# A change to a kernel

A Trainium2 kernel in Tile for eight cores. Each change is traced through the code before it is run; then its result is given, and at the end why.

## The inputs

From the reference program:

~~~python
kernel_name = 'mk_conv_preact_d2_conv_nhwc128_6dbc7b'
~~~

The reference program's inputs, by name, type and shape, before any split over the cores:

~~~text
x: bfloat16 [1, 256, 256, 128]
L0_conv_mask: bfloat16 [1, 256, 256]
L0_conv_gamma: bfloat16 [128]
L0_conv_beta: bfloat16 [128]
L0_conv_Wq: bfloat16 [128, 256]
L0_conv_Wk: bfloat16 [128, 256]
L0_conv_Wv: bfloat16 [128, 256]
L0_conv_Wb: bfloat16 [128, 4]
L0_conv_Wu: bfloat16 [128, 256]
L0_conv_bu: bfloat16 [256]
L0_conv_Wo: bfloat16 [256, 128]
L0_conv_bo: bfloat16 [128]
L1_conv_w_in: bfloat16 [512, 128]
L1_conv_conv_w: bfloat16 [256, 1, 3, 3]
L1_conv_conv_b: bfloat16 [256]
L1_conv_x_proj_w: bfloat16 [4, 40, 256]
L1_conv_dt_w: bfloat16 [4, 256, 8]
L1_conv_dt_b: bfloat16 [4, 256]
L1_conv_A_logs: bfloat16 [1024, 16]
L1_conv_Ds: bfloat16 [1024]
L1_conv_ln_w: bfloat16 [256]
L1_conv_ln_b: bfloat16 [256]
L1_conv_w_out: bfloat16 [128, 256]
~~~

## The kernel

This version passes the check below. Parts that the changes do not touch are left out, as marked.

~~~python
import numpy as np
import concourse.bass as bass
from concourse import mybir
from concourse.kernels.custom_comms import mesh
bf = mybir.dt.bfloat16
f32 = mybir.dt.float32
i32 = mybir.dt.int32
OP = mybir.AluOpType
AF = mybir.ActivationFunctionType
AX = mybir.AxisListType
GROUPS = [list(range(8))]
PSUM = bass.MemoryType.PSUM
DRAM = bass.MemoryType.DRAM
def input_shard_spec():
    k8 = ("core_a", "core_b", "hbm")
    k4 = ("core_a", "core_b")
    return {
        "x": (None, k8, None, None),
        "L1_conv_x_proj_w": (k4, None, None),
        "L1_conv_dt_w": (k4, "hbm", None),
        "L1_conv_dt_b": (k4, "hbm"),
        "L1_conv_A_logs": (k8, None),
        "L1_conv_Ds": (k8,),
    }
def tile_plan():
# ... lines 26 to 31 left out
    tiles = [[] for _ in range(8)]
    for n, (a, b, turned) in enumerate(quads):
        t0 = (a, 15 - b) if turned else (a, b)
        A, B = t0
# ... lines 36 to 38 left out
    return tiles
def seen_as(j, k):
    if j < 28:
        gray = (0, 1, 3, 2)
        return (j // 4) * 4 + gray[gray[j % 4] ^ k]
    if j < 30:
        return 28 + ((j - 28) ^ (k >> 1))
    return 30 + ((j - 30) ^ ((k & 1) ^ (k >> 1)))
def kernel(tc, ins, outs):
# ... lines 48 to 52 left out
    tiles = tile_plan()
# ... lines 54 to 68 left out
        for j, (A, B) in enumerate(tiles[r]):
            own_np[r, 3 * j : 3 * j + 3] = [16 * (B % 8), 16 * A, B // 8]
    own_d = nc.inline_tensor(own_np, name="own_table")
    xg = nc.dram_tensor("xg", [128, 256, 2, 128], bf)
    pb_all = nc.dram_tensor("pb_all", [8, 4, 8192], bf)
    ys = nc.dram_tensor("ys", [128, 8, 8192], bf)
    yr = nc.dram_tensor("yr", [128, 8, 8192], bf)
    xod = nc.dram_tensor("xod", [128, 4, 2048], bf)
    dg = [nc.dram_tensor(f"dg{i}", [4, 32 * 8208], bf) for i in range(2)]
    x_in = ins["x"]
    W = {n[3:] if n.startswith("L0_") else n[8:]: a for n, a in ins.items() if n != "x"}
    V, S, P, T = nc.vector, nc.scalar, nc.gpsimd, nc.tensor
    with tc.tile_pool(name="const", bufs=1) as cp, tc.tile_pool(name="l1c", bufs=1) as kp:
        identf = cp.tile([128, 128], f32, name="identf")
        nc.sync.dma_start(identf[:], eye_d[:, :])
        ident = cp.tile([128, 128], bf, name="ident")
        V.tensor_copy(ident[:], identf[:])
        grp = cp.tile([128, 128], f32, name="grp")
        nc.sync.dma_start(grp[:], grp_d[:, :])
        mhalf = cp.tile([128, 64], f32, name="mhalf")
        V.memset(mhalf[:], -0.5)
        ones = cp.tile([128, 128], bf, name="ones")
        V.memset(ones[:], 1.0)
        onesf = cp.tile([128, 128], f32, name="onesf")
        V.memset(onesf[:], 1.0)
        ones256 = cp.tile([128, 128], bf, name="ones256")
        V.memset(ones256[:], 1.0 / 256.0)
        epsc = cp.tile([128, 1], f32, name="epsc")
        V.memset(epsc[:], 1e-5)
        r2 = cp.tile([128, 1], f32, name="r2")
        b2 = cp.tile([128, 1], f32, name="b2")
        def group_norm_affine(pool, psum, blocks, rt, bt, eps, tag):
            gram = psum.tile([128, 512], f32, name="gram", tag="gram")
            n = len(blocks)
            for i, blk in enumerate(blocks):
                T.matmul(gram[:, 0:128], blk, blk, start=(i == 0), stop=(i == n - 1))
            gsum = psum.tile([128, 512], f32, name="gsum", tag="gsum")
            for i, blk in enumerate(blocks):
                T.matmul(gsum[:, 0:1], blk, ones[:, 0:1], start=(i == 0), stop=(i == n - 1))
            st = pool.tile([128, 2], f32, name="st" + tag)
            dg = pool.tile([128, 128], f32, name="dg" + tag)
            V.tensor_copy(st[:, 0:1], gsum[:, 0:1])
            V.tensor_tensor(dg[:], gram[:, 0:128], identf[:], OP.mult)
            V.reduce_sum(st[:, 1:2], dg[:], axis=AX.X)
            sg = pool.tile([128, 8, 2], f32, name="sg" + tag)
            mesh.tile_mesh_allgather_device(tc, sg[:], st[:], "R p f -> S p R f", replica_groups=GROUPS)
            tot = pool.tile([128, 2], f32, name="tot" + tag)
            V.reduce_sum(tot[:], sg[:].rearrange("p r f -> p f r"), axis=AX.X)
            mps = psum.tile([128, 512], f32, name="mps", tag="gsum")
            T.matmul(mps[:, 0:2], grp[:], tot[:], start=True, stop=True)
            mv = pool.tile([128, 2], f32, name="mv" + tag)
            V.tensor_copy(mv[:], mps[:, 0:2])
            sq = pool.tile([128, 1], f32, name="sq" + tag)
            V.tensor_tensor(sq[:], mv[:, 0:1], mv[:, 0:1], OP.mult)
            va = pool.tile([128, 1], f32, name="va" + tag)
            V.tensor_tensor(va[:], mv[:, 1:2], sq[:], OP.subtract)
            vb = pool.tile([128, 1], f32, name="vb" + tag)
            V.tensor_scalar(vb[:], va[:], 0.0, eps, OP.max, OP.add)
            P.tensor_tensor(rt[:], vb[:], mhalf[:, 0:1], OP.pow)
            V.scalar_tensor_tensor(bt[:], mv[:, 0:1], -1.0, rt[:], OP.mult, OP.mult)
        sel = kp.tile([128, 4, 128], bf, name="sel")
        wc = kp.tile([128, 9, 256], bf, name="wc")
        wx = kp.tile([128, 2, 96], bf, name="wx")
        dtw = kp.tile([8, 128], bf, name="dtw")
        sv = kp.tile([128, 8], f32, name="sv")
        negA = kp.tile([128, 16], f32, name="negA")
        dsd = kp.tile([128, 128], bf, name="dsd")
        wz = kp.tile([128, 256], bf, name="wz")
        wout = kp.tile([128, 2, 128], bf, name="wout")
        lnw = kp.tile([128, 4], f32, name="lnw")
        with tc.tile_pool(name="l0", bufs=1) as lp, tc.tile_pool(name="l0w", bufs=2) as wp:
            xt = lp.tile([128, 64, 128], bf, name="xt")
# ... lines 141 to 145 left out
            wq = lp.tile([128, 256], bf, name="wq")
            wk = lp.tile([128, 256], bf, name="wk")
            wv = lp.tile([128, 256], bf, name="wv")
            wu = lp.tile([128, 256], bf, name="wu")
            wb = lp.tile([128, 4], bf, name="wb")
            wo = lp.tile([128, 2, 128], bf, name="wo")
# ... lines 152 to 155 left out
            bo = lp.tile([1, 128], bf, name="bo")
            nc.scalar.dma_start(bo[:], W["conv_bo"].rearrange("(o c) -> o c", o=1))
            small = lp.tile([128, 4], bf, name="small")
# ... lines 159 to 161 left out
            smallf = lp.tile([128, 4], f32, name="smallf")
            V.tensor_copy(smallf[:], small[:])
            hbu = lp.tile([128, 2], f32, name="hbu")
            V.tensor_scalar(hbu[:], smallf[:, 2:4], 0.5, None, OP.mult)
            mfull = lp.tile([128, 2, 256], bf, name="mfull")
            nc.scalar.dma_start(mfull[:], W["conv_mask"][0].rearrange("(b p) v -> p b v", p=128))
            mown = lp.tile([32, 256], bf, name="mown")
# ... lines 169 to 171 left out
            r1 = lp.tile([128, 1], f32, name="r1")
            b1 = lp.tile([128, 1], f32, name="b1")
            xnT = lp.tile([128, 8192], bf, name="xnT")
            bias = lp.tile([128, 2, 4, 256], bf, name="bias")
            mT = lp.tile([128, 32, 2], f32, name="mT")
            x2 = lp.tile([128, 64, 128], bf, name="x2")
            with tc.tile_pool(name="l0pa", bufs=1, space=PSUM) as pa:
                group_norm_affine(lp, pa, [xt[:, i, :] for i in range(64)], r1, b1, 1e-5, "a")
                rb = lp.tile([128, 128], bf, name="rb")
                bb = lp.tile([128, 128], bf, name="bb")
                for src, dst in ((r1, rb), (b1, bb)):
                    rw = wp.tile([128, 128], f32, name="rw")
                    V.tensor_scalar(rw[:], onesf[:], src[:], None, OP.mult)
                    rp = pa.tile([128, 512], f32, name="rp", tag="gsum")
                    T.matmul(rp[:, 0:128], rw[:], identf[:], start=True, stop=True)
                    V.tensor_copy(dst[:], rp[:, 0:128])
                for b in range(2):
                    mp = pa.tile([128, 512], f32, name="mp", tag="gram")
                    T.matmul(mp[:, 0:32], mown[:, 128 * b : 128 * b + 128], ident[0:32, 0:32], start=True, stop=True)
                    V.tensor_copy(mT[:, :, b], mp[:, 0:32])
                st6 = lp.tile([128, 64, 6], f32, name="st6")
                mv = lp.tile([128, 64, 2], f32, name="mv")
                for q in range(8):
                    sl = slice(8 * q, 8 * q + 8)
                    x1 = wp.tile([128, 8, 128], bf, name="x1")
# ... lines 197 to 201 left out
                rs = lp.tile([128, 64], f32, name="rs")
                S.activation(rs[:], mv[:, :, 1], AF.Abs_reciprocal_sqrt, bias=epsc[:])
                nm = lp.tile([128, 64], f32, name="nm")
                V.scalar_tensor_tensor(nm[:], mv[:, :, 0], -1.0, rs[:], OP.mult, OP.mult)
                for q in range(16):
                    xn = wp.tile([128, 4, 128], bf, name="xn", bufs=3)
# ... lines 208 to 215 left out
                    tp = pa.tile([128, 512], bf, name="tp", tag="tp", bufs=2)
# ... lines 217 to 221 left out
                pbT = lp.tile([4, 8192], bf, name="pbT")
                for q in range(16):
                    pp = pa.tile([4, 512], f32, name="pp", tag="pp", bufs=2)
# ... lines 225 to 229 left out
                with (
                    tc.tile_pool(name="pre", bufs=1) as qp,
                    tc.tile_pool(name="prep", bufs=1, space=PSUM) as pq,
                ):
                    self32 = qp.tile([128, 512], f32, name="self32")
                    nc.sync.dma_start(self32[:], sel_d[bass.ds(kdir, 1), :, :].rearrange("o p f -> (o p) f"))
                    V.tensor_copy(sel[:].rearrange("p a b -> p (a b)"), self32[:])
                    wi = qp.tile([128, 2, 128], bf, name="wi")
                    cwt = qp.tile([128, 2, 9], bf, name="cwt")
                    cbt = qp.tile([128, 2], bf, name="cbt")
                    xpw = qp.tile([40, 2, 128], bf, name="xpw")
# ... lines 241 to 249 left out
                    cwv = qp.tile([128, 4, 18], f32, name="cwv")
# ... lines 251 to 259 left out
                    cws = qp.tile([128, 18], f32, name="cws")
                    nc.sync.dma_start(cws[:], cwv[:, bass.ds(kdir, 1), :].rearrange("p o t -> p (o t)"))
                    V.tensor_copy(sv[:, 0:2], cbt[:])
                    for hf in range(2):
                        for t in range(9):
                            ws = qp.tile([128, 128], bf, name="ws", bufs=2)
                            V.tensor_scalar(ws[:], wi[:, hf, :], cws[:, 9 * hf + t : 9 * hf + t + 1], None, OP.mult)
                            wps = pq.tile([128, 128], bf, name="wps", bufs=2)
# ... lines 268 to 270 left out
                    for hf in range(2):
                        xps = pq.tile([128, 128], bf, name="wps", bufs=2)
                        T.transpose(xps[:, 0:40], xpw[:, hf, :], ident[0:40, 0:40])
                        V.tensor_copy(wx[:, hf, 0:8], xps[:, 0:8])
                        V.tensor_copy(wx[:, hf, 48:64], xps[:, 8:24])
                        V.tensor_copy(wx[:, hf, 32:48], xps[:, 24:40])
                    dtl = qp.tile([128, 8], bf, name="dtl")
                    nc.sync.dma_start(dtl[:], W["dt_w"][0])
                    dps = pq.tile([128, 128], bf, name="wps", bufs=2)
                    T.transpose(dps[0:8, :], dtl[:], ident[:])
                    V.tensor_copy(dtw[:], dps[0:8, :])
                    sb_ = qp.tile([128, 8], bf, name="sb_")
# ... lines 283 to 289 left out
                    al = qp.tile([128, 16], bf, name="al")
                    nc.sync.dma_start(al[:], W["A_logs"][:, :])
                    ea = qp.tile([128, 16], f32, name="ea")
                    S.activation(ea[:], al[:], AF.Exp)
                    V.tensor_scalar(negA[:], ea[:], -1.0, None, OP.mult)
                    wzl = qp.tile([128, 2, 128], bf, name="wzl")
                    nc.sync.dma_start(wzl[:], W["w_in"][256:512, :].rearrange("(h d) c -> d h c", d=128))
                    wol = qp.tile([128, 256], bf, name="wol")
                    nc.sync.dma_start(wol[:], W["w_out"][:, :])
                    for hf in range(2):
                        zps = pq.tile([128, 128], bf, name="wps", bufs=2)
                        T.transpose(zps[:], wzl[:, hf, :], ident[:])
                        V.tensor_copy(wz[:, 128 * hf : 128 * hf + 128], zps[:])
                        ops_ = pq.tile([128, 128], bf, name="wps", bufs=2)
                        T.transpose(ops_[:], wol[:, 128 * hf : 128 * hf + 128], ident[:])
                        V.tensor_copy(wout[:, hf, :], ops_[:])
                pbs = lp.tile([128, 2, 4, 256], bf, name="pbs")
# ... lines 307 to 311 left out
                mb = lp.tile([128, 2, 256], f32, name="mb")
# ... lines 313 to 319 left out
            with (
                tc.tile_pool(name="l0pb", bufs=1, space=PSUM) as pb,
                tc.tile_pool(name="l0q", bufs=4) as rq,
                tc.tile_pool(name="l0r", bufs=3) as rp_,
            ):
                rows, units = {}, {}
                def project(row, kinds):
                    r = rows.setdefault(row, {})
                    xr = xnT[:, 256 * row : 256 * row + 256]
                    for kind, w in kinds:
                        pr = pb.tile([128, 2, 256], f32, name="pr", tag="pr", bufs=2)
                        for b in range(2):
                            if kind == "v":
                                T.matmul(pr[:, b, :], xr[:, 128 * b : 128 * b + 128], w[:], start=True, stop=True)
                            else:
                                T.matmul(pr[:, b, :], w[:, 128 * b : 128 * b + 128], xr, start=True, stop=True)
                        r["p" + kind] = pr
                def settle(row, kinds):
                    r = rows[row]
                    for kind in kinds:
                        pr = r.pop("p" + kind)
                        dst = rq.tile([128, 2, 256], bf, name=kind + "T")
# ... lines 342 to 351 left out
                def attend(m):
                    qb, r = m % 2, rows[m // 2]
                    sc = pb.tile([128, 4, 256], f32, name="sc", tag="sc", bufs=2)
# ... lines 355 to 366 left out
                def exps(m):
                    un = units[m]
                    un["ngm"] = rp_.tile([128, 4], f32, name="ngm")
                    V.tensor_reduce(un["ngm"][:], un["sc"][:], axis=AX.X, op=OP.max, negate=True)
                    un["E"] = rp_.tile([128, 4, 256], bf, name="E")
                    un["sm"] = rp_.tile([128, 4], f32, name="sm")
                    for h in range(4):
                        S.activation(
                            un["E"][:, h, :], un["sc"][:, h, :], AF.Exp, bias=un["ngm"][:, h : h + 1],
                            accum_out=un["sm"][:, h : h + 1],
                        )
                def normalise(m):
                    un = units[m]
                    ri = rp_.tile([128, 4], f32, name="ri")
                    V.reciprocal(ri[:], un["sm"][:])
                    un["En"] = rp_.tile([128, 4, 256], bf, name="En")
                    P.tensor_tensor(un["En"][:], un["E"][:], ri[:].unsqueeze(2).to_broadcast([128, 4, 256]), OP.mult)
                def turn(m):
                    un = units[m]
                    un["et"] = pb.tile([128, 8, 128], bf, name="et", tag="et", bufs=1)
                    for h in range(4):
                        for b in range(2):
                            T.transpose(un["et"][:, 2 * h + b, :], un["En"][:, h, 128 * b : 128 * b + 128], ident[:])
                def turned(m):
                    un = units[m]
                    un["ets"] = rp_.tile([128, 8, 128], bf, name="ets")
                    if m % 2 == 0:
                        V.tensor_copy(un["ets"][:], un["et"][:])
                    else:
                        S.copy(un["ets"][:], un["et"][:])
                def values(m):
                    un, r, qb = units[m], rows[m // 2], m % 2
                    ov = pb.tile([128, 2, 128], f32, name="ov", tag="of", bufs=1)
                    for h in range(4):
                        for b in range(2):
                            T.matmul(
                                ov[64 * (h % 2) : 64 * (h % 2) + 64, h // 2, :],
                                r["v"][:, b, 64 * h : 64 * h + 64], un["ets"][:, 2 * (2 * (h % 2) + h // 2) + b, :],
                                start=(b == 0), stop=(b == 1),
                            )
                    un["og"] = rp_.tile([128, 2, 128], bf, name="og")
                    V.scalar_tensor_tensor(
                        un["og"][:], r["u"][:, :, 128 * qb : 128 * qb + 128], 1.0, ov[:], OP.add, OP.mult
                    )
                def combine(m):
                    og = units.pop(m)["og"]
                    fo = pb.tile([128, 128], f32, name="fo", tag="of", bufs=1)
# ... lines 414 to 426 left out
                ET = mybir.EngineType
                with tc.manual_schedule(engines={ET.DVE, ET.Pool, ET.Activation, ET.PE}):
# ... lines 429 to 433 left out
                    for t in range(-1, 64 + 4):
                        if t == 4:
                            zer = rq.tile([128, 8208], bf, name="zer", bufs=1)
# ... lines 437 to 462 left out
            with tc.tile_pool(name="l0pc", bufs=1, space=PSUM) as pc:
                group_norm_affine(lp, pc, [x2[:, i, :] for i in range(64)], r2, b2, 1e-5, "b")
        def exchange(g):
            sl = slice(2048 * g, 2048 * g + 2048)
            mesh.tile_mesh_alltoall_device(tc, yr[:, :, sl], ys[:, :, sl], replica_groups=GROUPS)
        scan_phase(tc, nc, dict(
            xg=xg, ys=ys, sel=sel, wc=wc, wx=wx, dtw=dtw, sv=sv, negA=negA, dsd=dsd,
            ident=ident, r2=r2, b2=b2, rev=rev, where=where, dg=dg, own_d=own_d, pid=pid, xod=xod,
            ready=[max(t[0] for tl in tiles for t in tl[8 * g : 8 * g + 8]) for g in range(4)], exchange=exchange,
        ))
        final_phase(tc, nc, dict(
            xod=xod, yr=yr, ident=ident, ones256=ones256, wz=wz, wout=wout, lnw=lnw, r2=r2, b2=b2,
            epsc=epsc, tiles=tiles, out=outs[0],
        ))
def scan_phase(tc, nc, e):
    V, S, P, T = nc.vector, nc.scalar, nc.gpsimd, nc.tensor
    dg = e["dg"]
    xg, ys, sel, wc, wx, dtw, sv = e["xg"], e["ys"], e["sel"], e["wc"], e["wx"], e["dtw"], e["sv"]
    negA, dsd, ident = e["negA"], e["dsd"], e["ident"]
    r2, b2, rev, where = e["r2"], e["b2"], e["rev"], e["where"]
    NCH = 32
    NU = NCH * 32
    ET = mybir.EngineType
    with (
        tc.tile_pool(name="fix", bufs=1) as fx,
        tc.tile_pool(name="ld", bufs=1) as ld,
        tc.tile_pool(name="xcvp", bufs=3) as xp,
        tc.tile_pool(name="chk", bufs=2) as ck,
        tc.tile_pool(name="tmp", bufs=1) as tm,
        tc.tile_pool(name="eap", bufs=6) as ep,
        tc.tile_pool(name="cgp", bufs=5) as gp,
        tc.tile_pool(name="rows", bufs=2, space=DRAM) as dr,
        tc.tile_pool(name="pu", bufs=2, space=PSUM) as pu,
        tc.tile_pool(name="py", bufs=1, space=PSUM) as py,
        tc.tile_pool(name="pc", bufs=1, space=PSUM) as pc,
        tc.tile_pool(name="pp", bufs=1, space=PSUM) as pp,
    ):
        pads = [fx.tile([128, 10, 258], bf, name=f"pad{i}") for i in range(2)]
        for p_ in pads:
            P.memset(p_[:], 0.0)
        hs = [[fx.tile([128, 1028], bf, name=f"h{i}_{j}") for j in range(6)] for i in range(2)]
# ... lines 504 to 508 left out
        units = {}
        def at(step, fn, first=False):
            todo.setdefault(step, ([], []))[0 if first else 1].append(fn)
        tab = fx.tile([1, 96], i32, name="tab")
        nc.sync.dma_start(tab[:], e["own_d"][bass.ds(e["pid"], 1), :])
        def own_tile(j):
            p0 = nc.sync.value_load(tab[0:1, 3 * j : 3 * j + 1], min_val=0, max_val=112)
            s0 = nc.sync.value_load(tab[0:1, 3 * j + 1 : 3 * j + 2], min_val=0, max_val=240)
            b0 = nc.sync.value_load(tab[0:1, 3 * j + 2 : 3 * j + 3], min_val=0, max_val=1)
            jj = j % 8
            nc.sync.dma_start(
                e["xod"][16 * jj : 16 * jj + 16, j // 8].rearrange("h (w c) -> h w c", w=16),
                xg[bass.ds(p0, 16), bass.ds(s0, 16), bass.ds(b0, 1), :].rearrange("w h o c -> h w (o c)"),
            )
        for j in range(32):
            at(100 + 16 * j, lambda j=j: own_tile(j))
        def load_lines(g):
            xr = ld.tile([128, 8, 2, 128], bf, name="xr")
            xc = ld.tile([128, 8, 2, 128], bf, name="xc")
            nc.sync.dma_start(xr[:], xg[:, bass.ds(rev * (248 - 16 * g) + 8 * g, 8), :, :])
            f0, r0 = 8 * g, 248 - 8 * g
            p0 = rev * (r0 % 128 - f0 % 128) + f0 % 128
            bk = rev * (r0 // 128 - f0 // 128) + f0 // 128
            nc.sync.dma_start(
                xc[:], xg[bass.ds(p0, 8), :, bass.ds(bk, 1), :].rearrange("w (hb h) o c -> h w hb (o c)", hb=2)
            )
            lines[g] = (xr, xc)
        def light(step, pe, act):
            hold = {}
            def first():
                hold["t"] = pe()
            at(step, first)
            at(step + 1, lambda: act(hold["t"]), first=True)
        def orient(g, q):
            def pe():
                xr, xc = lines[g]
                if q % 2 and 32 * g - 81 + 2 * q < -8:
                    tp = pc.tile([128, 512], f32, name="cps")[:, :].rearrange("p (a b t) -> p a b t", a=2, b=2)
                else:
                    tp = pp.tile([128, 2, 2, 128], f32, name="tp", tag="pp")[:, :, :, :]
                for jj in range(2):
                    for b in range(2):
                        j = 2 * q + jj
                        o = tp[:, jj, b, :]
                        T.matmul(o, xr[:, j, b, :], sel[:, 0, :], start=True, stop=False)
                        T.matmul(o, xr[:, 7 - j, 1 - b, :], sel[:, 1, :], start=False, stop=False)
                        T.matmul(o, xc[:, j, b, :], sel[:, 2, :], start=False, stop=False)
                        T.matmul(o, xc[:, 7 - j, 1 - b, :], sel[:, 3, :], start=False, stop=True)
                return tp
            def act(tp):
                pad, prev = pads[g % 2], pads[(g + 1) % 2]
                S.activation(
                    pad[:, 1 + 2 * q : 3 + 2 * q, 1:257], tp.rearrange("p a b t -> p a (b t)"),
                    AF.Identity, bias=b2[:], scale=r2[:],
                )
                if q == 0 and g > 0:
                    S.copy(pad[:, 0, :], prev[:, 8, :])
                    S.copy(prev[:, 9, :], pad[:, 1, :])
                if q == 3 and g == NCH - 1:
                    V.memset(pad[:, 9, :], 0.0)
            return pe, act
        def conv(c, grp, part):
            s, hf = divmod(grp, 2)
            ch = chunks[c]
            if grp == 0 and part == 0:
                ch["xcv"] = xp.tile([128, 2, 2048], bf, name="xcv")
            if part == 0:
                if 32 * c - 69 + 4 * grp < -8:
                    ch["cps"] = pu.tile([128, 2, 512], f32, name="u")[:, 0, :]
                else:
                    ch["cps"] = pc.tile([128, 512], f32, name="cps")[:, :]
            cps, pad = ch["cps"], pads[c % 2]
            for t in (3 * part, 3 * part + 1, 3 * part + 2):
                lo, po = divmod(t, 3)
                T.matmul(
                    cps.rearrange("p (a b) -> p a b", a=2), wc[:, t, 128 * hf : 128 * hf + 128],
                    pad[:, 2 * s + lo : 2 * s + lo + 2, po : po + 256], start=(t == 0), stop=(t == 8),
                )
        def conv_out(c, grp):
            s, hf = divmod(grp, 2)
            ch = chunks[c]
            S.activation(
                ch["xcv"][:, hf, 512 * s : 512 * s + 512], ch["cps"], AF.Identity, bias=sv[:, hf : hf + 1]
            )
        def silu(c):
            f = chunks[c]["xcv"][:].rearrange("p a b -> p (a b)")
            for q in range(4):
                S.activation(f[:, 1024 * q : 1024 * q + 1024], f[:, 1024 * q : 1024 * q + 1024], AF.Silu)
        def proj(c, s):
            ch = chunks[c]
            def pe():
                if s == 0:
                    ch["rw"] = tm.tile([48, 2048], bf, name="rw")
                xps = pp.tile([128, 512], f32, name="xps", tag="pp")
                for hf in range(2):
                    T.matmul(
                        xps[0:48, :], wx[:, hf, 0:48], ch["xcv"][:, hf, 512 * s : 512 * s + 512],
                        start=(hf == 0), stop=(hf == 1),
                    )
                return xps
            def act(xps):
                S.copy(ch["rw"][:, 512 * s : 512 * s + 512], xps[0:48, :])
                if s == 3:
                    ch["cd"] = dr.tile([16, 2048], bf, name="cd")
                    nc.sync.dma_start(ch["cd"][:], ch["rw"][32:48, :])
            return pe, act
        def tokens_b(c):
            ch = chunks[c]
            def pe():
                bp = pp.tile([128, 512], f32, name="bp", tag="pp")
                for b in range(16):
                    for hf in range(2):
                        T.matmul(
                            bp[:, 16 * b : 16 * b + 16],
                            ch["xcv"][:, hf, b::16],
                            wx[:, hf, 48:64], start=(hf == 0), stop=(hf == 1),
                        )
                return bp
            def act(bp):
                ch["bts"] = ck.tile([128, 16, 16], bf, name="bts")
                S.copy(ch["bts"][:].rearrange("p a b -> p (a b)"), bp[:, 0:256])
                for g in range(4):
                    nc.sync.dma_start(
                        dg[c % 2][g].rearrange("(p x) -> p x", x=8208)[:, 0:8192]
                        .rearrange("p (b x) -> p b x", x=512)[:, :, 0:16],
                        ch["bts"][32 * g : 32 * g + 32],
                    )
            return pe, act
        def delta(c, s):
            ch = chunks[c]
            def pe():
                dps = pp.tile([128, 512], f32, name="dps", tag="pp")
                T.matmul(dps[:], dtw[:], ch["rw"][0:8, 512 * s : 512 * s + 512], start=True, stop=True)
                return dps
            def act(dps):
                if s == 0:
                    ch["dl"] = ck.tile([128, 2048], f32, name="dl")
                S.activation(ch["dl"][:, 512 * s : 512 * s + 512], dps[:], AF.Identity, bias=sv[:, 2:3])
            return pe, act
        def softplus(c):
            dl = chunks[c]["dl"]
            for q in range(2):
                S.activation(dl[:, 1024 * q : 1024 * q + 1024], dl[:, 1024 * q : 1024 * q + 1024], AF.Softplus)
        def delta_x(c, s):
            ch = chunks[c]
            if s == 0:
                ch["dx"] = tm.tile([128, 2048], bf, name="dx")
            sl = slice(512 * s, 512 * s + 512)
            P.tensor_tensor(ch["dx"][:, sl], ch["dl"][:, sl], ch["xcv"][:, 0, sl], OP.mult)
        def turn(c, s):
            ch = chunks[c]
            def pe():
                tq = pp.tile([128, 4, 128], bf, name="tq", tag="pp")
                for b in range(4):
                    T.transpose(
                        tq[:, b, :],
                        ch["dx"][:, 4 * s + b :: 16], ident[:],
                    )
                return tq
            def act(tq):
                if s == 0:
                    ch["dxT"] = ck.tile([128, 16, 128], bf, name="dxT")
                S.copy(ch["dxT"][:, 4 * s : 4 * s + 4, :], tq[:])
            return pe, act
        def diagonals(c):
            ch = chunks[c]
            ch["D"] = ck.tile([128, 16, 32, 16], bf, name="D")
            for g in range(4):
                nc.sync.dma_start(
                    ch["D"][32 * g : 32 * g + 32].rearrange("p b c n -> p (b c n)"),
                    dg[c % 2][g, 0:262144].rearrange("(p x) -> p x", x=8192),
                )
        for c in range(NCH):
            s0 = 32 * c
            at(s0 - 92, lambda c=c: load_lines(c))
            for q in range(4):
                light(s0 - 81 + 2 * q, *orient(c, q))
                light(s0 - 31 + q, *proj(c, q))
                light(s0 - 25 + q, *delta(c, q))
                at(s0 - (17, 15, 14, 12)[q], lambda c=c, q=q: delta_x(c, q))
                light(s0 - 10 + q, *turn(c, q))
            light(s0 - 27, *tokens_b(c))
            for grp in range(8):
                for part in range(3):
                    at(s0 - 69 + 4 * grp + part, lambda c=c, grp=grp, part=part: conv(c, grp, part))
                at(s0 - 69 + 4 * grp + 3, lambda c=c, grp=grp: conv_out(c, grp), first=True)
            at(-1 if c == 1 else s0 - 37, lambda c=c: silu(c))
            at(s0 - 21, lambda c=c: softplus(c))
            at(s0 - 20, lambda c=c: diagonals(c))
        def fetch(k):
            c, hf, n = k // 32, k // 16 % 2, k % 16
            ch = chunks[c]
            ct = ep.tile([128, 1024], bf, name="ct")
            nc.sync.dma_start(ct[:], ch["cd"][n, 1024 * hf : 1024 * hf + 1024].partition_broadcast(128))
            ea = ep.tile([128, 1024], bf, name="ea")
            S.activation(ea[:], ch["dl"][:, 1024 * hf : 1024 * hf + 1024], AF.Exp, scale=negA[:, n : n + 1])
            units[k] = dict(ct=ct, ea=ea)
        def inputs(k):
            c, hf, n = k // 32, k // 16 % 2, k % 16
            ch = chunks[c]
            u = pu.tile([128, 2, 512], f32, name="u")
# ... lines 710 to 718 left out
        def scan(k):
            n = k % 16
            un = units[k]
            par, slot, off = k // 16 % 2, n % 6, 4 - n // 6
            h = hs[par][slot]
            V.tensor_tensor_scan(
                h[:, off : off + 1024], un["ea"][:], un["u"][:].rearrange("p a b -> p (a b)"),
                hs[1 - par][slot][:, off + 1023 : off + 1024], OP.mult, OP.add,
            )
            cg = gp.tile([128, 1024], bf, name="cg")
            P.tensor_tensor(cg[:], h[:, off : off + 1024], un["ct"][:], OP.mult)
            un["cg"] = cg
        acc = {}
        def output(k):
            c, hf, n = k // 32, k // 16 % 2, k % 16
            if n == 0:
                yp = py.tile([128, 1024], f32, name="yp")
# ... lines 736 to 748 left out
            if n == 15:
                if c % 2 == 0 and hf == 0:
                    acc["yt"] = tm.tile([128, 16, 16, 16], bf, name="yt")
# ... lines 752 to 757 left out
                if c % 2 == 1 and hf == 1:
                    for B in range(16):
                        r, j = where[(c // 2, B)]
                        nc.sync.dma_start(
                            ys[:, r, 256 * j : 256 * j + 256], yt[:, B].rearrange("p l q -> p (l q)")
                        )
                    for g in range(4):
                        if e["ready"][g] == c // 2:
                            e["exchange"](g)
        with tc.manual_schedule(engines={ET.DVE, ET.Pool, ET.Activation, ET.PE, ET.SP}):
            for k in range(-92, NU + 5):
                early, late = todo.pop(k, ((), ()))
                for fn in early:
                    fn()
# ... lines 772 to 782 left out
def final_phase(tc, nc, e):
    V, S, P, T = nc.vector, nc.scalar, nc.gpsimd, nc.tensor
    xod, yr, ident, ones256, epsc = e["xod"], e["yr"], e["ident"], e["ones256"], e["epsc"]
    wz, wout, lnw, r2, b2 = e["wz"], e["wout"], e["lnw"], e["r2"], e["b2"]
    tiles, out = e["tiles"], e["out"]
    with (
        tc.tile_pool(name="fin", bufs=1) as fp,
        tc.tile_pool(name="fyl", bufs=3) as fy,
        tc.tile_pool(name="fgp", bufs=1) as fgp,
        tc.tile_pool(name="fw", bufs=2) as fw,
        tc.tile_pool(name="fps", bufs=2, space=PSUM) as ps,
    ):
        xo = fp.tile([128, 4, 16, 128], bf, name="xo")
        nc.sync.dma_start(xo[:].rearrange("p g w c -> p g (w c)"), xod[:, :, :])
        yls = {}
        def load_y(q):
            yls[q] = fy.tile([128, 8, 4, 256], bf, name="yl")
            nc.sync.dma_start(
                yls[q][:].rearrange("p r j t -> p r (j t)"), yr[:, :, 1024 * q : 1024 * q + 1024]
            )
        for q in range(3):
            load_y(q)
        zT = fp.tile([128, 2, 4, 16, 8, 16], bf, name="zT")
        fins = {}
        row, col = 16 * 256 * 128, 16 * 128
        def write_out(g, fg):
            n = 0
            for r in range(8):
                for jj in range(0, 8, 2):
                    A, B = tiles[r][8 * g + jj]
                    C, D = tiles[r][8 * g + jj + 1]
                    base = out[0, 16 * A : 16 * A + 16, 16 * B : 16 * B + 16, :]
                    dst = bass.AP(
                        base.tensor, base.offset, [[(C - A) * row + (D - B) * col, 2], [256 * 128, 16], [1, col]]
                    )
                    eng = nc.scalar if g == 3 and n % 2 else nc.sync
                    eng.dma_start(
                        dst, fg[16 * jj : 16 * jj + 32, r, :]
                    )
                    n += 1
        def z_in(i):
            g, w0 = divmod(i, 4)
            tp = ps.tile([128, 512], bf, name="tp", tag="b")
            for w in range(4):
                T.transpose(tp[:, 128 * w : 128 * w + 128], xo[:, g, 4 * w0 + w, :], ident[:])
            xoT = fw.tile([128, 512], bf, name="xoT")
            V.tensor_scalar(xoT[:], tp[:], r2[:], b2[:], OP.mult, OP.add)
            return xoT
        def z_out(i, xoT):
            g, w0 = divmod(i, 4)
            for hf in range(2):
                zp = ps.tile([128, 512], f32, name="zp", tag="a")
                T.matmul(zp[:], wz[:, 128 * hf : 128 * hf + 128], xoT[:], start=True, stop=True)
                S.activation(
                    zT[:, hf, g, 4 * w0 : 4 * w0 + 4].rearrange("p w j h -> p (w j h)"), zp[:], AF.Silu
                )
        st = [dict() for _ in range(16)]
        yzs = {}
        def sum_directions(t):
            g, jp = divmod(t, 4)
            q = t // 2
            yl = yls[q]
            yp = ps.tile([128, 2, 2, 256], f32, name="yp", tag="yp")
            for hf in range(2):
                for jt in range(2):
                    j = 2 * t + jt
                    for k in range(4):
                        src = yl[:, 2 * k + hf, seen_as(j, k) - 4 * q, :]
                        if k >= 2:
                            src = src[:, ::-1]
                        if k % 2 == 0:
                            src = src.rearrange("p (l q) -> p q l", l=16)
                        else:
                            src = src.rearrange("p (l q) -> p l q", l=16)
                        T.matmul(
                            yp[:, hf, jt, :].rearrange("p (w h) -> p w h", w=16), ident[:], src,
                            start=(k == 0), stop=(k == 3),
                        )
            ysb = fw.tile([128, 2, 512], bf, name="ysb")
            S.copy(ysb[:], yp[:].rearrange("p f j t -> p f (j t)"))
            st[t]["ysb"] = ysb
            if t % 2 == 1 and q + 3 < 8:
                load_y(q + 3)
        def centre(t):
            ysb = st[t].pop("ysb")
            mp = ps.tile([128, 512], f32, name="mp", tag="a")
            for hf in range(2):
                T.matmul(mp[:], ones256[:], ysb[:, hf, :], start=(hf == 0), stop=(hf == 1))
            yc = fw.tile([128, 2, 512], bf, name="yc", bufs=3)
            for hf in range(2):
                V.tensor_tensor(yc[:, hf, :], ysb[:, hf, :], mp[:], OP.subtract)
            sq = fw.tile([128, 2, 512], bf, name="sq")
            V.tensor_tensor(sq[:], yc[:], yc[:], OP.mult)
            st[t].update(yc=yc, sq=sq)
        def spread(t):
            sq = st[t].pop("sq")
            vp = ps.tile([128, 512], f32, name="vp", tag="a")
            for hf in range(2):
                T.matmul(vp[:], ones256[:], sq[:, hf, :], start=(hf == 0), stop=(hf == 1))
            rs = fw.tile([128, 512], bf, name="rs")
            S.activation(rs[:], vp[:], AF.Abs_reciprocal_sqrt, bias=epsc[:])
            st[t]["rs"] = rs
        def gate(t):
            g, jp = divmod(t, 4)
            if jp == 0:
                yzs[g] = fw.tile([128, 2, 16, 8, 16], bf, name="yz")
            yz, yc, rs = yzs[g], st[t].pop("yc"), st[t].pop("rs")
            yn = fw.tile([128, 2, 512], bf, name="yn")
            V.tensor_tensor(yn[:], yc[:], rs[:].unsqueeze(1).to_broadcast([128, 2, 512]), OP.mult)
            for hf in range(2):
                V.tensor_scalar(
                    yn[:, hf, :], yn[:, hf, :], lnw[:, hf : hf + 1], lnw[:, 2 + hf : 3 + hf], OP.mult, OP.add
                )
                for jt in range(2):
                    P.tensor_tensor(
                        yz[:, hf, :, 2 * jp + jt, :],
                        yn[:, hf, 256 * jt : 256 * jt + 256].rearrange("p (w h) -> p w h", w=16),
                        zT[:, hf, g, :, 2 * jp + jt, :], OP.mult,
                    )
        def project_out(g, w0):
            if w0 == 0:
                fins[g] = fw.tile([128, 16, 128], bf, name="fin")
            op = ps.tile([128, 4, 128], f32, name="op", tag="b")
            for w in range(4):
                for hf in range(2):
                    T.matmul(
                        op[:, w, :], yzs[g][:, hf, 4 * w0 + w].rearrange("p j h -> p (j h)"), e["wout"][:, hf, :],
                        start=(hf == 0), stop=(hf == 1),
                    )
            V.tensor_tensor(fins[g][:, 4 * w0 : 4 * w0 + 4, :], op[:], xo[:, g, 4 * w0 : 4 * w0 + 4, :], OP.add)
            if w0 == 3:
                fg = fgp.tile([128, 8, 2048], bf, name="fg")
                mesh.tile_mesh_allgather_device(
                    tc, fg[:], fins[g][:].rearrange("p w c -> p (w c)"), "R p f -> S p R f", replica_groups=GROUPS,
                )
                write_out(g, fg)
        ET = mybir.EngineType
        with tc.manual_schedule(engines={ET.DVE, ET.Pool, ET.PE}):
            xt = None
            for i in range(17):
                nxt = z_in(i) if i < 16 else None
                if i > 0:
                    z_out(i - 1, xt)
                xt = nxt
            for t in range(16 + 6):
# ... lines 928 to 933 left out
                if 0 <= t - 3 < 16:
                    gate(t - 3)
# ... lines 936 to 940 left out
~~~

## The check

Each version is built for the chip and then run in the instruction-level simulator with its race detector on. The run must end, and the outputs must be finite and agree with the reference within bounds. A version can fail by a data race, a semaphore race, a deadlock, NaN or inf, wrong values, a read of memory that it has not written, or a refusal by the build. The simulator fills memory that was never written with NaN and refuses most reads of bytes that still belong to an earlier tile. Tile gives a tile its slot at its first write; tiles of one tag take their slots in the order in which the code first writes them, while other ready work may be reordered; a deadlock over slots is found when the kernel is built.

## Change 1, to the kernel above

~~~diff
--- before.py
+++ after.py
@@ -71,8 +71,8 @@
     own_d = nc.inline_tensor(own_np, name="own_table")
     xg = nc.dram_tensor("xg", [128, 256, 2, 128], bf)
     pb_all = nc.dram_tensor("pb_all", [8, 4, 8192], bf)
-    ys = nc.dram_tensor("ys", [128, 8, 8192], bf)
-    yr = nc.dram_tensor("yr", [128, 8, 8192], bf)
+    ys = [nc.dram_tensor(f"ys{g}", [128, 8, 2048], bf) for g in range(4)]
+    yr = [nc.dram_tensor(f"yr{g}", [128, 8, 2048], bf) for g in range(2)]
     xod = nc.dram_tensor("xod", [128, 4, 2048], bf)
     dg = [nc.dram_tensor(f"dg{i}", [4, 32 * 8208], bf) for i in range(2)]
     x_in = ins["x"]
@@ -272,7 +272,7 @@
                         xps = pq.tile([128, 128], bf, name="wps", bufs=2)
                         T.transpose(xps[:, 0:40], xpw[:, hf, :], ident[0:40, 0:40])
                         V.tensor_copy(wx[:, hf, 0:8], xps[:, 0:8])
-                        V.tensor_copy(wx[:, hf, 48:64], xps[:, 8:24])
+                        V.tensor_copy(wx[:, hf, 64:80], xps[:, 8:24])
                         V.tensor_copy(wx[:, hf, 32:48], xps[:, 24:40])
                     dtl = qp.tile([128, 8], bf, name="dtl")
                     nc.sync.dma_start(dtl[:], W["dt_w"][0])
@@ -462,17 +462,16 @@
                             values(t - 3)
             with tc.tile_pool(name="l0pc", bufs=1, space=PSUM) as pc:
                 group_norm_affine(lp, pc, [x2[:, i, :] for i in range(64)], r2, b2, 1e-5, "b")
-        def exchange(g):
-            sl = slice(2048 * g, 2048 * g + 2048)
-            mesh.tile_mesh_alltoall_device(tc, yr[:, :, sl], ys[:, :, sl], replica_groups=GROUPS)
+        def exchange(g, dst):
+            mesh.tile_mesh_alltoall_device(tc, dst, ys[g][:, :, :], replica_groups=GROUPS)
         scan_phase(tc, nc, dict(
             xg=xg, ys=ys, sel=sel, wc=wc, wx=wx, dtw=dtw, sv=sv, negA=negA, dsd=dsd,
             ident=ident, r2=r2, b2=b2, rev=rev, where=where, dg=dg, own_d=own_d, pid=pid, xod=xod,
-            ready=[max(t[0] for tl in tiles for t in tl[8 * g : 8 * g + 8]) for g in range(4)], exchange=exchange,
+            ready=[max(t[0] for tl in tiles for t in tl[8 * g : 8 * g + 8]) for g in range(4)], exchange=exchange, yr=yr,
         ))
         final_phase(tc, nc, dict(
             xod=xod, yr=yr, ident=ident, ones256=ones256, wz=wz, wout=wout, lnw=lnw, r2=r2, b2=b2,
-            epsc=epsc, tiles=tiles, out=outs[0],
+            epsc=epsc, tiles=tiles, out=outs[0], exchange=exchange,
         ))
 def scan_phase(tc, nc, e):
     V, S, P, T = nc.vector, nc.scalar, nc.gpsimd, nc.tensor
@@ -542,7 +541,7 @@
         def orient(g, q):
             def pe():
                 xr, xc = lines[g]
-                if q % 2 and 32 * g - 81 + 2 * q < -8:
+                if q % 2 and 32 * g - 82 + 2 * q < -8:
                     tp = pc.tile([128, 512], f32, name="cps")[:, :].rearrange("p (a b t) -> p a b t", a=2, b=2)
                 else:
                     tp = pp.tile([128, 2, 2, 128], f32, name="tp", tag="pp")[:, :, :, :]
@@ -598,16 +597,16 @@
             ch = chunks[c]
             def pe():
                 if s == 0:
-                    ch["rw"] = tm.tile([48, 2048], bf, name="rw")
+                    ch["rw"] = tm.tile([80, 2048], bf, name="rw")
                 xps = pp.tile([128, 512], f32, name="xps", tag="pp")
                 for hf in range(2):
                     T.matmul(
-                        xps[0:48, :], wx[:, hf, 0:48], ch["xcv"][:, hf, 512 * s : 512 * s + 512],
+                        xps[0:80, :], wx[:, hf, 0:80], ch["xcv"][:, hf, 512 * s : 512 * s + 512],
                         start=(hf == 0), stop=(hf == 1),
                     )
                 return xps
             def act(xps):
-                S.copy(ch["rw"][:, 512 * s : 512 * s + 512], xps[0:48, :])
+                S.copy(ch["rw"][:, 512 * s : 512 * s + 512], xps[0:80, :])
                 if s == 3:
                     ch["cd"] = dr.tile([16, 2048], bf, name="cd")
                     nc.sync.dma_start(ch["cd"][:], ch["rw"][32:48, :])
@@ -617,12 +616,10 @@
             def pe():
                 bp = pp.tile([128, 512], f32, name="bp", tag="pp")
                 for b in range(16):
-                    for hf in range(2):
-                        T.matmul(
-                            bp[:, 16 * b : 16 * b + 16],
-                            ch["xcv"][:, hf, b::16],
-                            wx[:, hf, 48:64], start=(hf == 0), stop=(hf == 1),
-                        )
+                    T.matmul(
+                        bp[:, 16 * b : 16 * b + 16], ch["rw"][64:80, b::16], ident[64:80, 64:80],
+                        start=True, stop=True,
+                    )
                 return bp
             def act(bp):
                 ch["bts"] = ck.tile([128, 16, 16], bf, name="bts")
@@ -682,19 +679,19 @@
             s0 = 32 * c
             at(s0 - 92, lambda c=c: load_lines(c))
             for q in range(4):
-                light(s0 - 81 + 2 * q, *orient(c, q))
-                light(s0 - 31 + q, *proj(c, q))
-                light(s0 - 25 + q, *delta(c, q))
-                at(s0 - (17, 15, 14, 12)[q], lambda c=c, q=q: delta_x(c, q))
+                light(s0 - 82 + 2 * q, *orient(c, q))
+                light(s0 - (31, 30, 29, 27)[q], *proj(c, q))
+                light(s0 - 24 + q, *delta(c, q))
+                at(s0 - (17, 16, 14, 13)[q], lambda c=c, q=q: delta_x(c, q))
                 light(s0 - 10 + q, *turn(c, q))
-            light(s0 - 27, *tokens_b(c))
+            light(s0 - 26, *tokens_b(c))
             for grp in range(8):
                 for part in range(3):
                     at(s0 - 69 + 4 * grp + part, lambda c=c, grp=grp, part=part: conv(c, grp, part))
                 at(s0 - 69 + 4 * grp + 3, lambda c=c, grp=grp: conv_out(c, grp), first=True)
             at(-1 if c == 1 else s0 - 37, lambda c=c: silu(c))
-            at(s0 - 21, lambda c=c: softplus(c))
-            at(s0 - 20, lambda c=c: diagonals(c))
+            at(s0 - 20, lambda c=c: softplus(c))
+            at(s0 - 19, lambda c=c: diagonals(c))
         def fetch(k):
             c, hf, n = k // 32, k // 16 % 2, k % 16
             ch = chunks[c]
@@ -759,11 +756,11 @@
                     for B in range(16):
                         r, j = where[(c // 2, B)]
                         nc.sync.dma_start(
-                            ys[:, r, 256 * j : 256 * j + 256], yt[:, B].rearrange("p l q -> p (l q)")
+                            ys[j // 8][:, r, 256 * (j % 8) : 256 * (j % 8) + 256], yt[:, B].rearrange("p l q -> p (l q)")
                         )
-                    for g in range(4):
+                    for g in range(2):
                         if e["ready"][g] == c // 2:
-                            e["exchange"](g)
+                            e["exchange"](g, e["yr"][g][:, :, :])
         with tc.manual_schedule(engines={ET.DVE, ET.Pool, ET.Activation, ET.PE, ET.SP}):
             for k in range(-92, NU + 5):
                 early, late = todo.pop(k, ((), ()))
@@ -787,7 +784,7 @@
     tiles, out = e["tiles"], e["out"]
     with (
         tc.tile_pool(name="fin", bufs=1) as fp,
-        tc.tile_pool(name="fyl", bufs=3) as fy,
+        tc.tile_pool(name="fyl", bufs=2) as fy,
         tc.tile_pool(name="fgp", bufs=1) as fgp,
         tc.tile_pool(name="fw", bufs=2) as fw,
         tc.tile_pool(name="fps", bufs=2, space=PSUM) as ps,
@@ -795,14 +792,16 @@
         xo = fp.tile([128, 4, 16, 128], bf, name="xo")
         nc.sync.dma_start(xo[:].rearrange("p g w c -> p g (w c)"), xod[:, :, :])
         yls = {}
-        def load_y(q):
-            yls[q] = fy.tile([128, 8, 4, 256], bf, name="yl")
-            nc.sync.dma_start(
-                yls[q][:].rearrange("p r j t -> p r (j t)"), yr[:, :, 1024 * q : 1024 * q + 1024]
-            )
-        for q in range(3):
-            load_y(q)
-        zT = fp.tile([128, 2, 4, 16, 8, 16], bf, name="zT")
+        def load_y(g):
+            yls[g] = fy.tile([128, 8, 8, 256], bf, name="yl")
+            flat = yls[g][:].rearrange("p r j t -> p r (j t)")
+            if g < 2:
+                nc.sync.dma_start(flat, yr[g][:, :, :])
+            else:
+                e["exchange"](g, flat)
+        load_y(0)
+        load_y(1)
+        zs = {}
         fins = {}
         row, col = 16 * 256 * 128, 16 * 128
         def write_out(g, fg):
@@ -830,24 +829,25 @@
             return xoT
         def z_out(i, xoT):
             g, w0 = divmod(i, 4)
+            if w0 == 0:
+                zs[g] = fw.tile([128, 2, 16, 8, 16], bf, name="zT")
             for hf in range(2):
                 zp = ps.tile([128, 512], f32, name="zp", tag="a")
                 T.matmul(zp[:], wz[:, 128 * hf : 128 * hf + 128], xoT[:], start=True, stop=True)
                 S.activation(
-                    zT[:, hf, g, 4 * w0 : 4 * w0 + 4].rearrange("p w j h -> p (w j h)"), zp[:], AF.Silu
+                    zs[g][:, hf, 4 * w0 : 4 * w0 + 4].rearrange("p w j h -> p (w j h)"), zp[:], AF.Silu
                 )
         st = [dict() for _ in range(16)]
         yzs = {}
         def sum_directions(t):
             g, jp = divmod(t, 4)
-            q = t // 2
-            yl = yls[q]
+            yl = yls[g]
             yp = ps.tile([128, 2, 2, 256], f32, name="yp", tag="yp")
             for hf in range(2):
                 for jt in range(2):
                     j = 2 * t + jt
                     for k in range(4):
-                        src = yl[:, 2 * k + hf, seen_as(j, k) - 4 * q, :]
+                        src = yl[:, 2 * k + hf, seen_as(j, k) - 8 * g, :]
                         if k >= 2:
                             src = src[:, ::-1]
                         if k % 2 == 0:
@@ -861,8 +861,8 @@
             ysb = fw.tile([128, 2, 512], bf, name="ysb")
             S.copy(ysb[:], yp[:].rearrange("p f j t -> p f (j t)"))
             st[t]["ysb"] = ysb
-            if t % 2 == 1 and q + 3 < 8:
-                load_y(q + 3)
+            if jp == 3 and g < 2:
+                load_y(g + 2)
         def centre(t):
             ysb = st[t].pop("ysb")
             mp = ps.tile([128, 512], f32, name="mp", tag="a")
@@ -882,23 +882,27 @@
             rs = fw.tile([128, 512], bf, name="rs")
             S.activation(rs[:], vp[:], AF.Abs_reciprocal_sqrt, bias=epsc[:])
             st[t]["rs"] = rs
+        def scale(t):
+            yc, rs = st[t].pop("yc"), st[t].pop("rs")
+            yn = fw.tile([128, 2, 512], bf, name="yn")
+            V.tensor_tensor(yn[:], yc[:], rs[:].unsqueeze(1).to_broadcast([128, 2, 512]), OP.mult)
+            ya = fw.tile([128, 2, 512], bf, name="ya")
+            for hf in range(2):
+                S.activation(
+                    ya[:, hf, :], yn[:, hf, :], AF.Identity, bias=lnw[:, 2 + hf : 3 + hf], scale=lnw[:, hf : hf + 1]
+                )
+            st[t]["ya"] = ya
         def gate(t):
             g, jp = divmod(t, 4)
             if jp == 0:
                 yzs[g] = fw.tile([128, 2, 16, 8, 16], bf, name="yz")
-            yz, yc, rs = yzs[g], st[t].pop("yc"), st[t].pop("rs")
-            yn = fw.tile([128, 2, 512], bf, name="yn")
-            V.tensor_tensor(yn[:], yc[:], rs[:].unsqueeze(1).to_broadcast([128, 2, 512]), OP.mult)
+            ya = st[t].pop("ya")
             for hf in range(2):
-                V.tensor_scalar(
-                    yn[:, hf, :], yn[:, hf, :], lnw[:, hf : hf + 1], lnw[:, 2 + hf : 3 + hf], OP.mult, OP.add
-                )
-                for jt in range(2):
-                    P.tensor_tensor(
-                        yz[:, hf, :, 2 * jp + jt, :],
-                        yn[:, hf, 256 * jt : 256 * jt + 256].rearrange("p (w h) -> p w h", w=16),
-                        zT[:, hf, g, :, 2 * jp + jt, :], OP.mult,
-                    )
+                V.tensor_tensor(
+                    yzs[g][:, hf, :, 2 * jp : 2 * jp + 2, :].rearrange("p w j h -> p j w h"),
+                    ya[:, hf, :].rearrange("p (j w h) -> p j w h", j=2, w=16),
+                    zs[g][:, hf, :, 2 * jp : 2 * jp + 2, :].rearrange("p w j h -> p j w h"), OP.mult,
+                )
         def project_out(g, w0):
             if w0 == 0:
                 fins[g] = fw.tile([128, 16, 128], bf, name="fin")
@@ -918,13 +922,15 @@
                 write_out(g, fg)
         ET = mybir.EngineType
         with tc.manual_schedule(engines={ET.DVE, ET.Pool, ET.PE}):
-            xt = None
-            for i in range(17):
-                nxt = z_in(i) if i < 16 else None
-                if i > 0:
-                    z_out(i - 1, xt)
-                xt = nxt
-            for t in range(16 + 6):
+            def gates(g):
+                held = None
+                for i in range(4 * g, 4 * g + 5):
+                    nxt = z_in(i) if i < 4 * g + 4 else None
+                    if held is not None:
+                        z_out(i - 1, held)
+                    held = nxt
+            gates(0)
+            for t in range(16 + 5):
                 if t < 16:
                     sum_directions(t)
                 if 0 <= t - 1 < 16:
@@ -932,7 +938,11 @@
                 if 0 <= t - 2 < 16:
                     spread(t - 2)
                 if 0 <= t - 3 < 16:
-                    gate(t - 3)
+                    scale(t - 3)
+                if 0 <= t - 4 < 16:
+                    gate(t - 4)
+                if t % 4 == 0 and 4 <= t <= 12:
+                    gates(t // 4)
                 if 8 <= t < 20:
                     project_out((t - 8) // 4, t % 4)
             for w0 in range(4):
~~~

### Trace

1. The diff in order.
 - `ys` becomes four DRAM tensors [128,8,2048], and `yr` becomes two.
 - B weights move from `wx` columns 48:64 to 64:80.
 - `exchange(g, dst)` takes a destination; the dicts gain `yr` and `exchange`.
 - `orient` starts one step earlier, and its condition uses -82.
 - `rw` becomes [80,2048]; `proj` multiplies by `wx[:, hf, 0:80]`.
 - `tokens_b` turns `rw[64:80, b::16]` against `ident[64:80, 64:80]`.
 - Steps of `proj`, `delta`, `delta_x`, `tokens_b`, `softplus` and `diagonals` move.
 - `ys` stores are split by `j // 8`; only g = 0, 1 are exchanged in the scan.
 - `fyl` has 2 slots of 32 KiB; g = 2, 3 are exchanged straight into SBUF.
 - `zT` becomes per-group with two slots; `scale` is split from `gate`; the gating product moves from Pool to DVE; `gates(g)` is interleaved.

2. DRAM names. `ys[j // 8][:, r, 256 * (j % 8) : ...]` covers 2048 columns per group: j=0 gives tensor 0, column 0; j=13 gives tensor 1, columns 1280:1536; j=31 gives tensor 3, columns 1792:2048. This matches the old offset 256j. `exchange` for g=0,1 is emitted after the stores of chunk row `ready[g]`, so all stores of that group precede it. Groups 2 and 3 are read only in the final phase, after all stores. Names `e["yr"]` and `e["exchange"]` exist in both dicts that use them.

3. `wx` columns. `proj` now reads 0:80. Printed writes are 0:8, 32:48 and 64:80. Are 8:32 and 48:64 written? The previous version already read 8:32 in `wx[:, hf, 0:48]`, so some unprinted line (268 to 270 are left out) fills at least that range. Whether it fills 48:64 cannot be seen. The tile is 96 wide, wider than any printed use, which is consistent with a whole-tile fill but does not prove it. This stays a residual risk of an unwritten read, not a finding.

4. `tokens_b` operands. The stationary operand is [16,128], the moving one [16,16]; both start at partition 64, a legal row tile. Output is `bp[:, 16b:16b+16]` on 128 partitions. The diagonal block of `ident` is an identity, so each result is B for tokens b, b+16, ..., the order `xcv[:, hf, b::16]` gave. B is rounded to bf16 in `rw`, and the identity product keeps it, so `bts` has the same rounding. Sixteen `start=True` groups in one bank each write other columns and never accumulate, so cleared bits do no harm.

5. Does a row tile at 64 collide with one at 0 in the `pp` bank? The Trainium skill's PSUM page says different row tiles may not write one bank at the same time. All sixteen matmuls of `bp` share row tile 64. The preceding `xps` is copied out by ACT before `bp` takes the single slot, and `bp` is copied before the next tile. Those slot waits close it.

6. `pp` has one slot, so two `light` calls in one step would issue the write of the second tile before the read of the first. Steps modulo 32: orient 14, 16, 18, 20; proj 1, 2, 3, 5; tokens 6; delta 8 to 11; turn 22 to 25. All differ, and every `act` is at step+1 with `first=True`, before that step's `pe`. For c=0: proj at -31, -30, -29, -27, act at -26, then `tokens_b` at -26 in the late list. `rw` is therefore complete.

7. The `pc` borrowing. Odd q with 32g-82+2q < -8 gives -80, -76, -48, -44, -16, -12; the last act is at -11. Conv groups start at ..., -9 (in `pu`), -5 (first in `pc`). No overlap, and the condition agrees with the scheduled step.

8. Pad hazards. `orient(g,0)` acts at 32g-81. Conv of g-2 last reads that pad at 32(g-2)-39 = 32g-103. `prev[:, 9]` is written at 32(g-1)-49, before conv group 6 of g-1 at -45 needs it. `load_lines` at -92 precedes -82, and lines of g+1 load at 32g-60, after orient q=3 at -76. Closed.

9. Later steps. Delta acts at -23 to -20 are early, and `softplus` at -20 is late. `delta_x` runs at -17, -16, -14, -13, before turn at -10. `diagonals` at -19 follows the `dg` stores at -25. `rw` of c+1 is first written at s0+2, after the last delta at s0-21. The fetch lookahead is unprinted; `ep` holds 6 slots per tag, far less than 20.

10. Final slots. `yl` g=2 reuses slot 0 after `sum_directions(3)`, whose reads are emitted before `load_y(2)`; g=3 likewise after t=7. The first reads of g=2 are at t=8. `seen_as(j, k) - 8 * g`: every branch stays inside its group of four or two, so the index is 0 to 7.

11. Can a peer write into this core's `yl` slot while PE still reads the old tile? The `exchange` writes a tile that Tile sees as the next holder of the slot, and the kernel already reuses single-slot `fg` as an SBUF destination of `tile_mesh_allgather_device` four times. The all-to-all body is not printed; the Tile rules mention ready signals that peers wait for. Every core issues the collectives in the same order: t=3, t=7, then allgather at t=11, 15, 19 and the end. Their inputs do not depend on later Pool work, so no cycle appears. Whether the all-to-all waits for an SBUF destination as the allgather does is a residual risk.

12. `zs`: allocated before the loop and at t=4, 8, 12. `zs[2]` takes the slot of `zs[0]`, last read by `gate(3)` at t=7; `zs[3]` takes that of `zs[1]`, last read at t=11. `zs[1]` is first read at t=8. `yz` of g=2 starts at t=12, after `project_out(0,3)` at t=11. `gate(15)` runs at t=19, before the trailing `project_out(3, ...)`.

13. Rolling tiles. `yc` has three live at most (t-3, t-2, t-1), as `bufs=3` allows. `ya(t-3)` is written while `ya(t-4)` waits for `gate`; two slots hold them. `rs` and `sq` each need two. PSUM tags a, b, yp still total 2+2+4 = 8 banks, with readers emitted before reuse.

14. `gate` on DVE: each operand has three free dimensions, j, w, h (2, 16, 16), and the Trainium skill describes the two-tensor form as three 3-D patterns with the partition count apart. Both inputs start at partition 0. Index order j, w, h matches `yp[:, hf, jt, (w h)]`. `scale` uses Identity with per-partition float32 `lnw`, the same affine as before.

15. SBUF: `fyl` grows 16 KiB, `zT` shrinks 16 KiB, `ya` adds 4 KiB. Final pools hold 16+64+32+66 = 178 KiB; constants add about 11. This is under roughly 208 KiB.

16. No printed line fails. The riskiest new access is the remote write into the reused `yl` slot, closed locally by reads emitted before `load_y(g + 2)`; the unseen fill of `wx` 48:64 comes second. The forecast is a pass.

Verdict before the run: it passes the check (chance of passing: 77 in 100).

### Result

The version passed the check.

## Why change 1 passed

A near version deadlocked:

~~~text
concourse.bass_interp.DeadlockException: Deadlock detected!
Tile zT_58077 (needed by I-58080, InstActivation from kernel.py::837) is waiting for a slot of tag 'zT' (without tag= or offset=, a tile's tag is its name) of pool 'fw' (bufs=2); all of that tag's slots are held by zT_57770, zT_57869.
Tile zp_58091 (needed by I-58092, InstMatmult from kernel.py::836) is waiting for a slot of tag 'a' of pool 'fps' (bufs=2); all of that tag's slots are held by zp_58078, zp_58081.
[cut]
~~~

From that version to this one:

~~~diff
--- before.py
+++ after.py
@@ -942,6 +942,6 @@
                 if 0 <= t - 4 < 16:
                     gate(t - 4)
-                if t % 4 == 1 and t < 13:
-                    gates(t // 4 + 1)
+                if t % 4 == 0 and 4 <= t <= 12:
+                    gates(t // 4)
                 if 8 <= t < 20:
                     project_out((t - 8) // 4, t % 4)
~~~

The place most easily broken is the two-slot tag `zT`, reused by `zs[g] = fw.tile([128, 2, 16, 8, 16], bf, name="zT")`. The tile of group 2 takes group 0's slot, free only once `gate(3)` has read `zs[0]`. `gate(t - 4)` issues that read at t=7, and `if t % 4 == 0 and 4 <= t <= 12:` issues `gates(2)` at t=8. Likewise `gate(7)` comes at t=11 and `gates(3)` at t=12.

The near version issued `gates(2)` at t=5, before `gate(3)`. The message shows the resulting wait: `zT_58077`, needed by activation `I-58080`, waits while `zT_57770` and `zT_57869` (by the order of writes, groups 0 and 1) hold both slots. The activations that would free `zp_58078` and `zp_58081` therefore stall, and `zp_58091` cannot get a slot of tag `a`. By the printed order the cycle closes: PE stops at that matmul, which belongs to `z_out(9)`, so the transposes of `z_in(11)` behind it do not run, DVE waits for them to write `xoT`, and `gate(3)` stands behind that write on DVE.

The rule comes from the code and the message: under `tc.manual_schedule`, which lists DVE and PE, the last read of a slot's old tile must be issued before the first write of its successor, if that read stands behind work on those engines that the write holds up. No chip run is shown.

The trace in hindsight. The forecast was right. Step 12 decided it: it set the last reads of `zs[0]` and `zs[1]` at t=7 and t=11 against allocations at t=8 and t=12, exactly the order the near version lacked. Step 16 called the `yl` slot the riskiest access; the near run broke at `zT` instead.

Steps 3, 9 and 11 rested on unprinted lines: the fill of `wx` 48:64, the fetch lookahead and the body of the all-to-all. No printed line reads rows 48:64 of `rw`, so a NaN there would not show in the outputs; by the check's rule against reading unwritten memory, the pass still settles for this simulator run that the fill exists, and that the exchange into SBUF raised no reported race. It settles nothing about the chip.

To carry over. When a whole-kernel tile becomes per-group tiles in a few slots under a fixed engine order, compare the step that issues the last read of the slot's old tile with the step that issues the new tile's first write, counting any delay added to the reader.
